# A change to a kernel

A Trainium2 kernel in raw Bass. Each change is traced through the code before it is run; then its result is given, and at the end why.

## The inputs

From the reference program:

~~~python
kernel_name = 'mk_adaln_d2_jaxref_r8_1db97b'
~~~

The reference program's inputs, by name, type and shape:

~~~text
L0_attn_x: float32 [32, 256, 128]
L0_attn_Wq: float32 [128, 128]
L0_attn_bq: float32 [128]
L0_attn_Wk: float32 [128, 128]
L0_attn_bk: float32 [128]
L0_attn_Wv: float32 [128, 128]
L0_attn_bv: float32 [128]
L0_attn_Wo: float32 [128, 128]
L0_attn_bo: float32 [128]
L0_attn_scale: float32 [1]
L0_ffn_router_w: float32 [8, 128]
L0_ffn_w_fc: float32 [8, 128, 512]
L0_ffn_b_fc: float32 [8, 512]
L0_ffn_w_proj: float32 [8, 512, 128]
L0_ffn_b_proj: float32 [8, 128]
L0_c: float32 [32, 128]
L0_wmod: float32 [128, 768]
L1_attn_Wq: float32 [128, 128]
L1_attn_Wk: float32 [128, 128]
L1_attn_Wv: float32 [128, 128]
L1_attn_Wo: float32 [128, 128]
L1_attn_lambda_q1: float32 [4]
L1_attn_lambda_k1: float32 [4]
L1_attn_lambda_q2: float32 [4]
L1_attn_lambda_k2: float32 [4]
L1_attn_subln_w: float32 [8]
L1_ffn_Wr: float32 [128, 8]
L1_ffn_br: float32 [8]
L1_ffn_W1: float32 [8, 128, 128]
L1_ffn_b1: float32 [8, 128]
L1_ffn_W2: float32 [8, 128, 128]
L1_ffn_b2: float32 [8, 128]
L1_c: float32 [32, 128]
L1_wmod: float32 [128, 768]
~~~

## The kernel

This version passes the check below. Parts that the changes do not touch are left out, as marked.

~~~python
from contextlib import ExitStack
import numpy as np
import concourse.bass as bass
from concourse import mybir
F32, BF16, I32 = mybir.dt.float32, mybir.dt.bfloat16, mybir.dt.int32
ALU, ACT, AX = mybir.AluOpType, mybir.ActivationFunctionType, mybir.AxisListType
P = 128
D = 128
T = 256
QB = T // P
NEXP = 8
HID = 512
EPS = 1e-5
NC8 = 8
PAIR = D // NC8
TERMS_K = [0, 1, 2, 0, 1, 0]
TERMS_Q = [0, 0, 0, 1, 1, 2]
NT = len(TERMS_K)
ROWS = NT * PAIR
BIG = -1e30
LAMBDA_INIT = float(0.8 - 0.6 * np.exp(-0.3 * 12))
HEADS = [2, 4]
HD = [8, 4]
GROUPS = [4, 8]
AUNITS = [12, 32]
SLOTS = 10
BUFS = 3
C_ID, C_LT, C_MA, C_MC, C_PERM, C_ROT, C_COS, C_SIN, C_HM = 0, 128, 256, 384, 512, 640, 768, 1024, 1280
C_TRI, C_REG, C_CAP, C_IOTA = 1286, 1350, 1358, 1366
def sizes(nb):
    tokens = nb * T
    tiles = 2 * tokens // P + NEXP - 1
    return tokens + P, tiles, tokens // NEXP, C_IOTA + tiles
# ... lines 34 to 52 left out
    which = (feat % 8) // 2
# ... lines 54 to 56 left out
    for L in range(2):
# ... lines 58 to 63 left out
    def __init__(self, sem, nb, n, by):
        self.sem, self.nb, self.n, self.by = sem, nb, n, by
    def at(self, L, b, k=None):
        done = (self.nb * self.n[0] if L else 0) + b * self.n[L] + (self.n[L] if k is None else k)
        return done * self.by
def wait(eng, event, L, b, k=None, own=None):
    value = event.at(L, b, k)
    if not isinstance(value, int) or value > 0:
        eng.wait_ge(event.sem, value)
        if own is not None and not isinstance(value, int):
            eng.sem_inc(own, 1)
def build(nc, NB, ins, out):
    ctx = ExitStack()
    with ctx:
        def sb(name, shape, dt=F32):
            return ctx.enter_context(nc.sbuf_tensor(name, shape, dt))
        def psum(name, cols):
            return ctx.enter_context(nc.psum_tensor(name, [P, cols], F32))
        def sem(name):
            return ctx.enter_context(nc.semaphore(name))
        def event(name, n0=1, n1=None, by=1):
            return Event(sem(name), NB, [n0, n0 if n1 is None else n1], by)
        X = sb("X", [P, NB * QB, D])
        REGION, TILES0, CAP, cols = sizes(NB)
        TPB = NB * QB
        CON = sb("CON", [P, cols])
        IDB = sb("IDB", [P, P], BF16)
        MAB = sb("MAB", [P, 4, P], BF16)
        MCB = sb("MCB", [P, 4, P], BF16)
        LTB = sb("LTB", [P, P], BF16)
        COSS, SINS = sb("COSS", [P, T]), sb("SINS", [P, T])
        WQP = sb("WQP", [P, 2, D])
        WKP = sb("WKP", [P, 2, D])
        WQR, WKR = sb("WQR", [P, D]), sb("WKR", [P, D])
        WVT, WOT = sb("WVT", [P, 2, D]), sb("WOT", [P, 2, D])
        BQK = sb("BQK", [P, 4])
        BVR = sb("BVR", [P, D])
        RWT = sb("RWT", [P, 3, NEXP])
        CA1T, SAT = sb("CA1T", [P, 2, 32]), sb("SAT", [P, 2, 32])
        LAMSEL = sb("LAMSEL", [P, 64])
        WSUB = sb("WSUB", [P, 8])
        NHALF = sb("NHALF", [P, 32])
        ST6, MV = sb("ST6", [P, 2, QB, 6]), sb("MV", [P, 2, QB, 2])
        RSTD, NMR = sb("RSTD", [P, 2, QB]), sb("NMR", [P, 2, QB])
        XN = sb("XN", [P, QB, D])
        HT = sb("HT", [P, T])
        T1, QK, RES = sb("T1", [P, 2, T]), sb("QK", [P, 2 * T]), sb("RES", [P, 2 * T])
        T2 = RES[:, :].rearrange("p (k t) -> p k t", k=2)
        PARTS = sb("PARTS", [P, 3, 2 * T], BF16)
        KU = sb("KU", [P, NC8, T], BF16)
        QS = sb("QS", [P, BUFS, NC8, T], BF16)
        KM = sb("KM", [P, BUFS, 4, NC8, T], BF16)
        VB = sb("VB", [P, BUFS, QB, 16, 32])
        MX = sb("MX", [P, QB * NC8 * 4])
        NM = sb("NM", [P, QB, 64], BF16)
        MTS = sb("MTS", [P, T], BF16)
        PT = sb("PT", [P, 4, 4 * T])
        OT = sb("OT", [P, 8, T])
        TOK = sb("TOK", [P, 8, QB, 4, 9])
        RS, RSL = sb("RS", [P, 64]), sb("RSL", [P, 64])
        TN = sb("TN", [P, 8, QB, 4, 8])
        AOU, SQ, AO = sb("AOU", [P, QB, D]), sb("SQ", [P, QB, D]), sb("AO", [P, QB, D])
        SS, RMS = sb("SS", [P, 32]), sb("RMS", [P, 32])
        AOT = sb("AOT", [P, T])
        MB = sb("MB", [P, 5, D])
        YG = sb("YG", [P, QB, D])
        H2 = sb("H2", [P, QB, D])
        H2T = sb("H2T", [P, T])
        GX = sb("GX", [P, QB, D])
        LG = sb("LG", [P, QB, NEXP])
        ONB = sb("ONB", [P, P], BF16)
        BRR = sb("BRR", [P, NEXP])
        CMP, EQ = sb("CMP", [P, QB, 64]), sb("EQ", [P, QB, 64])
        RK, OHS = sb("RK", [P, QB * NEXP]), sb("OHS", [P, QB, NEXP], BF16)
        OH = sb("OH", [P, TPB, 2, NEXP])
        OH1 = sb("OH1", [P, QB, NEXP])
        M1, L2, W = sb("M1", [P, QB]), sb("L2", [P, QB]), sb("W", [P, QB])
        LE, LX = sb("LE", [P, QB, NEXP]), sb("LX", [P, QB, NEXP])
        WALL = sb("WALL", [P, TPB, 2])
        SALL = sb("SALL", [P, TPB, 2])
        GALL = sb("GALL", [P, TPB])
        RC = sb("RC", [P, 2, NEXP])
        POS = sb("POS", [P, QB, NEXP])
        PO = sb("PO", [P, QB, 2, NEXP])
        PP, EO, KEEP = sb("PP", [P, QB]), sb("EO", [P, QB]), sb("KEEP", [P, QB])
        SIDX = sb("SIDX", [P, QB, 2], I32)
        SF = sb("SF", [P, QB])
        GI0, GI1 = sb("GI0", [P, TPB, 2], I32), sb("GI1", [P, TPB], I32)
        GIS = sb("GIS", [P, QB, 2], I32)
        GY = sb("GY", [P, QB, 2, D])
        GC = sb("GC", [P, QB, D])
        GBR = sb("GBR", [P, 2, D])
        CNT, NTI, NTF = sb("CNT", [P, NEXP]), sb("NTI", [P, NEXP], I32), sb("NTF", [P, NEXP])
        BT, ADJ = sb("BT", [P, NEXP]), sb("ADJ", [P, NEXP])
        BT8 = sb("BT8", [P, 64])
        CNTI = sb("CNTI", [1, NEXP], I32)
        TE, ROW = sb("TE", [1, TILES0], I32), sb("ROW", [1, TILES0], I32)
        LIM = sb("LIM", [1, 1])
        WFC = sb("WFC", [P, NEXP * HID])
        ONE3 = sb("ONE3", [3, P], BF16)
        B1T = RWT[:, 1, :]
        KMF = [KM[:, k, :, :, :].rearrange("p a b c -> p (a b c)").bitcast(F32) for k in range(3)]
        XIN = [KMF[0][:, D * k:D * k + D] for k in range(4)]
        XTT = [KMF[0][:, 512 + D * k:640 + D * k] for k in range(2)]
        HS = [KMF[0][:, 1024 + HID * k:1024 + HID * (k + 1)] for k in range(2)]
        WPR = [KMF[k][:, 2048:4096] for k in range(2)]
        OTF = OT[:, :, :].rearrange("p a t -> p (a t)")
        HTT = [OTF[:, HID * k:HID * (k + 1)] for k in range(2)]
        YO = [OTF[:, 1024 + D * k:1152 + D * k] for k in range(4)]
        BFP = QS[0:3, :, :, :].rearrange("p b c t -> p (b c t)")[:, 0:NEXP * (HID + D)]
        KMW, KMX = KMF[(NB - 3) % 3], KMF[(NB - 2) % 3]
        W1S, W2S, B2R = KMW[:, 0:1024], KMW[:, 1024:2048], KMW[:, 2048:3072]
        CW = min(512, CAP)
        KC = CW // P
        XC = [KMX[:, 512 * k:512 * k + CW] for k in range(4)]
        XCT = [KMX[:, 2048 + 512 * k:2048 + 512 * k + CW] for k in range(2)]
        HC = [KMX[:, 3072 + 512 * k:3072 + 512 * k + CW] for k in range(2)]
        YC = [OTF[:, 512 * k:512 * k + CW] for k in range(2)]
        CHUNKS = NEXP * CAP // CW
        WORK = PT[:, :, :].rearrange("p a t -> p (a t)")
        ZERO, ZFILL = OT[:, 0, 0:D], KMF[2][:, 2048:3072]
        AB = [psum(f"AB{i}", 512) for i in range(2)]
        CS = [psum(f"CS{i}", 1024) for i in range(2)]
        OB, MI = psum("OB", 512), psum("MI", 512)
        MIB = MI[:, :].bitcast(BF16)
        TURN = [MI, OB, AB[0], AB[1]]
        parts_dram = nc.dram_tensor("parts_dram", [BUFS, 2, 3, P, T], BF16, kind="Internal").ap()
        max_dram = nc.dram_tensor("max_dram", [BUFS, 64, T], BF16, kind="Internal").ap()
        xs0 = nc.dram_tensor("xs0", [NEXP * REGION, D], F32, kind="Internal").ap()
        ys0 = nc.dram_tensor("ys0", [TILES0 * P, D], F32, kind="Internal").ap()
        xs1 = nc.dram_tensor("xs1", [NEXP * CAP, D], F32, kind="Internal").ap()
        ys1 = nc.dram_tensor("ys1", [NEXP * CAP, D], F32, kind="Internal").ap()
        bias_dram = nc.dram_tensor("bias_dram", [3, NEXP * (HID + D)], BF16, kind="Internal").ap()
        mod_dram = nc.dram_tensor("mod_dram", [2, 32, 5, D], F32, kind="Internal").ap()
# ... lines 198 to 222 left out
        e_posps, e_pos, e_slot = event("e_posps"), event("e_pos", 3, 2), event("e_slot", 3, 9)
        e_sc, e_gx = event("e_sc", 4, 2, 16), event("e_gx", 0, 1)
        e_gis, e_gat, e_gbr = event("e_gis", 0, 1), event("e_gat", 0, 4, 16), event("e_gbr", 0, 1, 16)
        e_cmb, e_x2 = event("e_cmb", 0, 5), event("e_x2", 0, 1)
        e_h2T, e_h2t, e_lgps, e_lg = event("e_h2T"), event("e_h2t"), event("e_lgps"), event("e_lg")
        w_pool, w_pe, w_dve, w_sp = sem("w_pool"), sem("w_pe"), sem("w_dve"), sem("w_sp")
        s_ld, s_w, s_ones = sem("s_ld"), sem("s_w"), sem("s_ones")
# ... lines 230 to 242 left out
        IDF = CON[:, C_ID:C_ID + P]
        PERM, ROT = CON[:, C_PERM:C_PERM + P], CON[:, C_ROT:C_ROT + P]
        WRAW = KM[:, 0, :, :, :].rearrange("p a b c -> p (a b c)").bitcast(F32)
        wraw = [WRAW[:, k * D:(k + 1) * D] for k in range(8)]
        WMOD = [WRAW[:, 1024 + 768 * L:1024 + 768 * (L + 1)] for L in range(2)]
        S = KM[:, 1, :, :, :].rearrange("p a b c -> p (a b c)").bitcast(F32)
        CC = [S[0:32, 128 * L:128 * L + 128] for L in range(2)]
        CE = [S[0:32, 256 + 128 * L:384 + 128 * L] for L in range(2)]
        MODR = [S[0:32, 512 + 768 * L:512 + 768 * (L + 1)] for L in range(2)]
        ROWS_OUT = [S[0:32, 2048 + 640 * L:2048 + 640 * (L + 1)].rearrange("p (k d) -> p k d", d=D) for L in range(2)]
        S2 = KM[:, 2, :, :, :].rearrange("p a b c -> p (a b c)").bitcast(F32)
        SIGN = [S2[0:32, 256 * L:256 * (L + 1)].rearrange("p (k d) -> p k d", d=D) for L in range(2)]
        MAG = [S2[0:32, 512 + 256 * L:512 + 256 * (L + 1)].rearrange("p (k d) -> p k d", d=D) for L in range(2)]
        CT = [S2[:, 1024 + 32 * L:1056 + 32 * L] for L in range(2)]
        BRAW = S2[:, 1100:1102]
        BO32 = S2[0:32, 1152:1280]
        LMB = S2[:, 1300:1316]
        LMP = S2[:, 1320:1328]
        LMS = S2[:, 1330:1332]
        LMX = S2[:, 1334:1337]
        RWS = S2[0:8, 1344:1472]
        SCL = S2[:, 1480:1481]
        B1S = S2[0:8, 1500:1628]
        BW = NEXP * (HID + D) // P
        BIAS, BRES = S2[:, 1700:1700 + BW], S2[:, 1740:1740 + BW]
        BPARTS = S2[:, 1800:1800 + 3 * BW // 2].bitcast(BF16).rearrange("p (k w) -> p k w", k=3)
        SV_SILU, SV_LAM, SV_MOD = 6, 8, 24
# ... lines 270 to 272 left out
        def steps(eng, step):
            for i in range(-2, loop_first):
                step(i, i % 3)
            with eng.Fori(loop_first, loop_first + loop_steps - 2, 3) as i:
                for r in range(3):
                    step(i + r, (loop_first + r) % 3)
            for i in range(loop_first + loop_steps, NB + 2):
                step(i, i % 3)
        def stages(i):
            if not isinstance(i, int):
                return True, True, True, True, True
            return i + 2 < NB, 0 <= i + 1 < NB, 0 <= i < NB, 0 <= i - 1 < NB, 0 <= i - 2 < NB
        def chunk(L, s):
            per = [[0, 2, 4, 6, 8, 9, 10, 11, 12, 12], [0, 4, 8, 12, 16, 20, 23, 26, 29, 32]][L]
            return range(per[s], per[s + 1]) if s < 9 else range(0)
        def group_of(L, s):
            if L == 0:
                return s // 2 if s < 8 and s % 2 == 1 else None
            return s - 1 if 1 <= s < 9 else None
        def heads(L, G):
            return [(G, g) if L else (2 * G + g // 2, g % 2) for g in range(4)]
        loads = []
        TAB_CNT, TAB_ALL = 2, 26
# ... lines 296 to 311 left out
        def _(sp):
            def load(dst, src):
                sp.dma_start(dst, src).then_inc(s_ld, 16)
                loads.append(1)
# ... lines 316 to 363 left out
            def layer(L):
                J = HEADS[L]
                def step(i, ph):
                    s1, s2, s3, s4, s5 = stages(i)
                    if s3:
                        n = 2 * J * NC8
                        wait(sp, e_mts, L, i, own=w_sp)
                        wait(sp, e_min, L, i - 3)
                        sp.dma_start(max_dram[ph, 0:n, :], MTS[0:n, :]).then_inc(e_mout.sem, 16)
                        wait(sp, e_mout, L, i, own=w_sp)
                        wait(sp, e_cmm, L, i - 3, own=w_sp)
                        sp.dma_start(QS[ROWS:ROWS + 2 * J, ph, :, :].rearrange("p c t -> p (c t)"),
                                     max_dram[ph, 0:n, :].rearrange("(r c) t -> r (c t)", c=NC8)
                                     ).then_inc(e_min.sem, 16)
                    if s4:
                        b = i - 1
                        wait(sp, e_h2, L, b - 1, own=w_sp)
                        sp.dma_start(MB[:, :, :].rearrange("p k d -> p (k d)"),
                                     bcast_rows(mod_dram, L, b)).then_inc(e_mb.sem, 16)
                    if L and isinstance(i, int) and i == NB:
                        wait(sp, e_cmm, L, NB - 3)
                        wait(sp, e_amm, L, NB - 3)
                        for dst, w in ((W1S, "W1"), (W2S, "W2")):
                            sp.dma_start(dst.rearrange("p (e f) -> p e f", e=NEXP),
                                         ins[f"L1_ffn_{w}"].rearrange("e c f -> c e f")).then_inc(c_w, 16)
                        sp.dma_start(B2R, ins["L1_ffn_b2"].rearrange("e f -> (e f)").partition_broadcast(P)
                                     ).then_inc(c_w, 16)
                    if s1 and L:
                        load_gb(i + 3)
                    if s1:
                        b, o = i + 2, (ph + 2) % 3
                        wait(sp, e_split, L, b)
                        wait(sp, e_qs, L, b - 3)
                        wait(sp, e_ku, L, b - 3, own=w_sp)
                        for part in range(3):
                            sp.dma_start(parts_dram[o, :, part].rearrange("q p t -> p q t"),
                                         PARTS[:, part, :].rearrange("p (q t) -> p q t", q=2)
                                         ).then_inc(e_pout.sem, 16)
                        wait(sp, e_pout, L, b, own=w_sp)
                        wait(sp, e_km, L, b - 1, own=w_sp)
                        for t0, n in ((0, 3), (3, 2), (5, 1)):
                            src = parts_dram[o, 1, TERMS_K[t0]:TERMS_K[t0] + n]
                            sp.dma_start(KU[PAIR * t0:PAIR * (t0 + n), :, :].rearrange("p c t -> p (c t)"),
                                         src.rearrange("a (r c) t -> (a r) (c t)", c=NC8)).then_inc(e_ku.sem, 16)
                        wait(sp, e_cmm, L, b - 3)
                        wait(sp, e_amm, L, b - 3, own=w_sp)
                        for t in range(NT):
                            sp.dma_start(QS[PAIR * t:PAIR * (t + 1), o, :, :].rearrange("p c t -> p (c t)"),
                                         parts_dram[o, 0, TERMS_Q[t]].rearrange("(r c) t -> r (c t)", c=NC8)
                                         ).then_inc(e_qs.sem, 16)
                def load_gb(b):
                    if isinstance(b, int) and b >= NB:
                        return
                    wait(sp, e_x2, L, b - 1, own=w_sp)
                    sp.dma_start(GBR[:, 0, :], bcast_rows(mod_dram, 0, b, 4)).then_inc(e_gbr.sem, 16)
                if L:
                    load_gb(0)
                steps(sp, step)
            def bcast_rows(dram, L, b, k=None):
                row = dram[L, bass.ds(b, 1)] if not isinstance(b, int) else dram[L, b:b + 1]
                if k is not None:
                    row = row[:, k:k + 1, :]
                return row.rearrange("b k d -> b (k d)").to_broadcast([P, (5 if k is None else 1) * D])
            layer(0)
            sp.wait_ge(e_cmm.sem, e_cmm.at(0, NB - 1))
            sp.wait_ge(s_bld, 96)
            sp.dma_start(BFP, bias_dram[:, :]).then_inc(s_bfp, 16)
            sp.wait_ge(s_tab, TAB_CNT)
            for e in range(NEXP):
                n = sp.value_load(CNTI[0:1, e:e + 1], min_val=0, max_val=NB * T)
                sp.dma_start(xs0[bass.ds(n + e * REGION, P), :], ZERO).then_inc(s_tail, 16)
            sp.wait_ge(s_tab, TAB_ALL)
            sp.wait_ge(s_tail, 16 * NEXP)
            sp.wait_ge(e_sc.sem, e_sc.at(0, NB - 1))
            def tile_load(t, r):
                if not isinstance(t, int) or t >= 4:
                    sp.wait_ge(f_xT, t - 3)
                row = sp.value_load(ROW[0:1, bass.ds(t, 1)], min_val=0, max_val=(NEXP - 1) * REGION + NB * T)
                sp.dma_start(XIN[r], xs0[bass.ds(row, P), :]).then_inc(f_x[r], 16)
            def tile_store(t, r):
                sp.wait_ge(f_yo, t + 1)
                sp.dma_start(ys0[bass.ds(t * P, P), :], YO[r]).then_inc(f_st[r], 16)
            for t in range(4):
                tile_load(t, t)
# ... lines 448 to 456 left out
            layer(1)
            sp.wait_ge(e_sc.sem, e_sc.at(1, NB - 1))
            sp.wait_ge(e_cmm.sem, e_cmm.at(1, NB - 1))
            for k in range(CHUNKS + 4):
                if k >= 4:
# ... lines 462 to 470 left out
            for b in range(NB + 1):
# ... lines 472 to 475 left out
                if b >= 1:
                    sp.wait_ge(o_a, b)
                    sp.dma_start(out[b - 1].rearrange("(q p) d -> p q d", p=P),
                                 X[:, QB * (b - 1):QB * b, :]).then_inc(o_st, 16)
            sp.wait_ge(o_st, 16 * NB)
        N_LD = 16 * len(loads)
        @block.scalar
        def _(act):
            act.wait_ge(s_ld, N_LD)
            for L in range(2):
                nc.scalar.activation(CE[L], CC[L], ACT.Exp, scale=-1.0).then_inc(s_sa, 1)
            n = 0
            outs = [(WQP[:, 0, :], D), (WKP[:, 0, :], D), (WVT[:, 0, :], D), (WOT[:, 0, :], D),
                    (WQP[:, 1, :], D), (WKP[:, 1, :], D), (WVT[:, 1, :], D), (WOT[:, 1, :], D),
                    (WQR[:, :], D), (WKR[:, :], D), (BQK[:, :], 4), (RWT[:, 0:2, :].rearrange("p a e -> p (a e)"), 2 * NEXP)]
            for k, (dst, w) in enumerate(outs):
                act.wait_ge(s_mm, k + 1)
                if k == 4:
                    nc.scalar.activation(dst, TURN[k % 4][:, 0:w], ACT.Copy, scale=float(HD[1]) ** -0.5).then_inc(s_ev, 1)
                else:
                    nc.scalar.activation(dst, TURN[k % 4][:, 0:w], ACT.Copy).then_inc(s_ev, 1)
            for L in range(2):
                act.wait_ge(s_mm, 13 + 3 * L)
                nc.scalar.activation(CT[L], TURN[(12 + 3 * L) % 4][:, 0:32], ACT.Copy).then_inc(s_ev, 1)
                for h in range(2):
                    act.wait_ge(s_mm, 14 + 3 * L + h)
                    nc.scalar.activation(MODR[L][:, 384 * h:384 * h + 384], TURN[(13 + 3 * L + h) % 4][0:32, 0:384], ACT.Copy
                                         ).then_inc(s_ev, 1)
            for k in range(4):
                act.wait_ge(s_mm, 19 + k)
                dst = (SAT if k % 2 == 0 else CA1T)[:, k // 2, :]
                nc.scalar.activation(dst, TURN[(18 + k) % 4][:, 0:32], ACT.Copy).then_inc(s_ev, 1)
            act.wait_ge(s_sv, SV_LAM)
            nc.scalar.activation(LMX[:, 0:2], LMS, ACT.Exp).then_inc(s_sa, 1)
            def layer(L):
                def step(i, ph):
                    s1, s2, s3, s4, s5 = stages(i)
                    for s in range(SLOTS):
                        if s4 and s < GROUPS[L] // 4:
                            tok(i - 1, 2 * s)
                            if s == 0:
                                tok(i - 1, 1)
# ... lines 518 to 537 left out
                        if s1 and s == 3 and L == 1:
                            wait(act, e_qkps, L, i + 2)
                            wait(act, e_split, L, i + 1)
                            nc.scalar.activation(QK[:, :], MI[:, :], ACT.Copy).then_inc(e_qk.sem, 1)
                        if s4 and s == 7:
                            wait(act, e_aoT, L, i - 1)
                            wait(act, e_y, L, i - 2)
                            nc.scalar.activation(AOT[:, :], MI[:, 0:T], ACT.Copy).then_inc(e_aot.sem, 1)
                        if s1 and s == 5 and L == 1:
                            b = i + 2
                            wait(act, e_vps, L, b)
                            wait(act, e_pv, L, b - 3)
                            nc.scalar.activation(VB[:, (ph + 2) % 3, :, :, 0:8],
                                                 MI[:, 0:T].rearrange("p (q h d) -> p q h d", q=QB, d=8),
                                                 ACT.Copy).then_inc(e_v.sem, 1)
                        if s5 and s == 4:
                            wait(act, e_h2T, L, i - 2)
                            wait(act, e_lgps, L, i - 3)
                            nc.scalar.activation(H2T[:, :], MI[:, 0:T], ACT.Copy).then_inc(e_h2t.sem, 1)
                        if s1 and s == 4 - L:
                            wait(act, e_qk, L, i + 2)
                            wait(act, e_pout, L, i + 1)
                            nc.scalar.activation(PARTS[:, 0, :], QK[:, :], ACT.Copy).then_inc(e_split.sem, 1)
                        if s5 and s == 8:
                            b = i - 2
                            wait(act, e_wt, L, b)
                            wait(act, e_gate, L, b - 1)
                            src, dst = (L2[:, :], W[:, :]) if L == 0 else (LE[:, :, :], LX[:, :, :])
                            nc.scalar.activation(dst, src, ACT.Exp).then_inc(e_wexp.sem, 1)
                        if s1 and s == 5 - L:
                            wait(act, e_split, L, i + 2, 2)
                            nc.scalar.activation(PARTS[:, 1, :], RES[:, :], ACT.Copy).then_inc(e_split.sem, 1)
                        if s2 and s == 9:
                            wait(act, e_nmT, L, i + 1)
                            wait(act, e_mout, L, i)
                            n = 2 * HEADS[L] * NC8
                            nc.scalar.activation(MTS[0:n, :], MIB[0:n, 0:T], ACT.Copy).then_inc(e_mts.sem, 1)
                        G = group_of(L, s)
                        if s3 and G is not None:
# ... lines 577 to 594 left out
                def tok(b, r):
                    wait(act, e_otT, L, b, r + 1)
                    wait(act, e_tn if L else e_ao, L, b - 1)
                    nc.scalar.activation(TOK[:, 2 * r:2 * r + 2, :, :, :].rearrange("p a q g d -> p (a q g) d"),
                                         MI[:, :].rearrange("p (x d) -> p x d", d=32)[:, :, 0:9], ACT.Copy
                                         ).then_inc(e_tok.sem, 1)
                def normed(dst, b, q, which):
                    return nc.scalar.activation(dst, X[:, bass.ds(b * QB + q, 1), :].rearrange("p a d -> p (a d)"),
                                                ACT.Identity, scale=RSTD[:, which, q:q + 1],
                                                bias=NMR[:, which, q:q + 1])
                def evac(i, r):
                    wait(act, e_pv, L, i, 2 * r + 2)
                    wait(act, e_otT, L, i - 1)
                    nc.scalar.activation(OT[:, 2 * r:2 * r + 2, :].rearrange("p g t -> p (g t)"), OB[:, :], ACT.Copy
                                         ).then_inc(e_ot.sem, 1)
                steps(act, step)
            layer(0)
            def gelu(t, r):
                act.wait_ge(f_h, t + 1)
                if not isinstance(t, int) or t >= 2:
                    act.wait_ge(f_hT, t - 1)
                nc.scalar.activation(HS[r % 2], AB[r % 2][:, :], ACT.Gelu_apprx_tanh).then_inc(f_g, 1)
            tile_loop(act, gelu, lambda t, r: None)
            layer(1)
            for k in range(CHUNKS + 1):
                if k < CHUNKS:
                    act.wait_ge(c_xT, k + 1)
                    if k >= 2:
                        act.wait_ge(c_h, k - 1)
                    nc.scalar.activation(XCT[k % 2], AB[k % 2][:, 0:CW], ACT.Copy).then_inc(c_xt, 1)
                if k >= 1:
                    n = k - 1
# ... lines 627 to 633 left out
        def _(pe):
# ... lines 635 to 637 left out
            def turn(rows, lo, hi, lhsT, rhs):
                if n[0] >= 4:
                    pe.wait_ge(s_ev, n[0] - 3)
                n[0] += 1
                return mm(TURN[(n[0] - 1) % 4][0:rows, lo:hi], lhsT, rhs, start=True, stop=True)
# ... lines 643 to 663 left out
            def layer(L):
                J = HEADS[L]
                def max_unit(b, o, u):
                    bank = AB[u % 2]
                    wait(pe, e_amax, L, b, u - 1)
                    if L == 1:
                        q, c, j = u // 16, u // 2 % 8, 2 * (u % 2)
                        mm(bank[:, :].rearrange("p (j t) -> p j t", j=2), QS[0:ROWS, o, c, q * P:q * P + P],
                           KM[0:ROWS, o, j:j + 2, c, :], start=True, stop=True).then_inc(e_amm.sem, 1)
                    elif u < 4:
                        for h in range(2):
                            mm(bank[:, 256 * h:256 * h + 256].rearrange("p (j t) -> p j t", j=2),
                               QS[0:ROWS, o, 2 * u + h, 0:P], KM[0:ROWS, o, 0:2, 2 * u + h, 0:P],
                               start=(h == 0), stop=False, skip_group_check=True)
                        mm(bank[:, :].rearrange("p (j t) -> p j t", j=4), IDB[:, :], MAB[:, :, :],
                           start=False, stop=True, skip_group_check=True).then_inc(e_amm.sem, 1)
                    else:
                        v = bank[:, :].rearrange("p (j t) -> p j t", j=2)
                        mm(v, QS[0:ROWS, o, u - 4, P:T], KM[0:ROWS, o, 0:2, u - 4, :],
                           start=True, stop=False, skip_group_check=True)
                        mm(v[:, :, P:T], IDB[:, :], MAB[:, 0:2, :],
                           start=False, stop=True, skip_group_check=True).then_inc(e_amm.sem, 1)
                def scores(b, o, G, kb):
                    n = 2 * G + kb
                    wait(pe, e_exp, L, b, n - 1)
                    w = T if L or kb == 0 else P
                    per_bank = 512 // w
                    for g, (c, j) in enumerate(heads(L, G)):
                        first = g % per_bank == 0
                        last = L == 1 and g == 3
                        m = mm(CS[n % 2][:, g * w:g * w + w], KM[:, o, j, c, kb * P:kb * P + P],
                               QS[:, o, c, T - w:T], start=first, stop=bool(L), skip_group_check=True)
                    if L == 0:
                        for bank in range(4 // per_bank):
                            v = CS[n % 2][:, 512 * bank:512 * bank + 512].rearrange("p (g t) -> p g t", t=w)
                            m = mm(v[:, :, 0:P], IDB[:, :], MCB[:, 0:per_bank, :],
                                   start=False, stop=True, skip_group_check=True)
                    m.then_inc(e_cmm.sem, 1)
                def values(b, o, G):
                    wait(pe, e_exp, L, b, 2 * G + 2)
                    if G % 2 == 0:
                        wait(pe, e_ot, L, b, G // 2)
                    for kb in range(2):
                        w = T if L or kb == 0 else P
                        for g, (c, j) in enumerate(heads(L, G)):
                            head = 2 * c + (j // 2 if L else j)
                            m = mm(OB[32 * g:32 * g + 32, (G % 2) * T + T - w:(G % 2) * T + T],
                                   VB[:, o, kb, head, :], PT[:, (2 * G + kb) % 4, g * w:g * w + w],
                                   start=(kb == 0), stop=(kb == 1), skip_group_check=True)
                    m.then_inc(e_pv.sem, 1)
                def step(i, ph):
# ... lines 715 to 717 left out
                    def bank_free():
                        if free[0]:
                            wait(pe, free[0][0], L, free[0][1], free[0][2])
                    def uses(event, b, k=None):
                        free[0] = (event, b, k)
                    def turn_out(r):
                        bank_free()
                        wait(pe, e_ot, L, i - 1, r + 1)
                        for x in range(4):
                            m = nc.tensor.transpose(MI[:, P * x:P * x + P],
                                                    OT[:, 2 * r + x // 2, P * (x % 2):P * (x % 2) + P], IDF)
                        m.then_inc(e_otT.sem, 1)
                        uses(e_tok, i - 1, r + 1)
                    pending = None
                    for s in range(SLOTS):
                        if s4 and s < GROUPS[L] // 4:
                            turn_out(2 * s)
                        G = group_of(L, s) if s3 else None
# ... lines 736 to 745 left out
                            scores(i, ph, G, 0)
                        for u in units[0:2]:
                            max_unit(i + 1, (ph + 1) % 3, u)
                        if G is not None:
                            scores(i, ph, G, 1)
                        if s4 and s < GROUPS[L] // 4:
                            turn_out(2 * s + 1)
                        if s1 and s == 1 + L:
# ... lines 754 to 821 left out
                                m = nc.tensor.transpose(MIB[0:n, P * q:P * q + P], NM[:, q, 0:n], IDB[:, :])
                            m.then_inc(e_nmT.sem, 1)
                            uses(e_mts, i + 1)
                        for u in units[2:]:
                            max_unit(i + 1, (ph + 1) % 3, u)
                        if G is not None:
                            if pending is not None:
# ... lines 829 to 836 left out
            def ahead(t, r):
                pe.wait_ge(f_x[r], 4 * (t - r) + 16)
                if not isinstance(t, int) or t >= 1:
                    pe.wait_ge(f_xt, t)
                nc.tensor.transpose(MI[:, 0:P], XIN[r], IDF).then_inc(f_xT, 1)
            def hidden(t, r, e):
                pe.wait_ge(f_xt, t + 1)
                if not isinstance(t, int) or t >= 2:
                    pe.wait_ge(f_g, t - 1)
                mm(AB[r % 2][:, :], XTT[r % 2], WFC[:, bass.ds(e * HID, HID)], start=True, stop=False)
                mm(AB[r % 2][:, :], ONE3[:, :], BFP[:, bass.ds(e * HID, HID)], start=False, stop=True
                   ).then_inc(f_h, 1)
            def turned(t, r):
                pe.wait_ge(f_g, t + 1)
                if not isinstance(t, int) or t >= 1:
                    pe.wait_ge(f_ht, t)
                for k in range(4):
                    m = nc.tensor.transpose(CS[0][:, P * k:P * k + P], HS[r % 2][:, P * k:P * k + P], IDF)
                m.then_inc(f_hT, 1)
            def project(t, r, e):
                pe.wait_ge(f_ht, t + 1)
                if not isinstance(t, int) or t >= 1:
                    pe.wait_ge(f_yo, t)
                for k in range(4):
                    mm(OB[:, 0:D], HTT[r % 2][:, P * k:P * k + P], WPR[k // 2][:, bass.ds((e + k % 2 * NEXP) * D, D)],
                       start=(k == 0), stop=False)
                mm(OB[:, 0:D], ONE3[:, :], BFP[:, bass.ds(e * D + NEXP * HID, D)], start=False, stop=True
                   ).then_inc(f_y, 1)
            def expert(t):
                return pe.value_load(TE[0:1, bass.ds(t, 1)], min_val=0, max_val=NEXP - 1)
            ahead(0, 0)
            hidden(0, 0, expert(0))
            ahead(1, 1)
            def tile(t, r, before):
                own = expert(t)
                turned(t - 1, (r + 3) % 4)
                hidden(t, r, own)
                project(t - 1, (r + 3) % 4, before)
                ahead(t + 1, (r + 1) % 4)
                return own
            loops = (TILES0 - 2) // 4
            with pe.Fori(1, 1 + 4 * loops - 3, 4) as i:
                before = expert(i - 1)
                for r in range(4):
                    before = tile(i + r, (1 + r) % 4, before)
            for t in range(1 + 4 * loops, TILES0 - 1):
                tile(t, t % 4, expert(t - 1))
            t = TILES0 - 1
            turned(t - 1, (t - 1) % 4)
            hidden(t, t % 4, expert(t))
# ... lines 887 to 918 left out
        def _(dve):
# ... lines 920 to 930 left out
            def link(ins):
                ins.then_inc(s_sv, 1)
                c[0] += 1
                dve.wait_ge(s_sv, c[0])
# ... lines 935 to 949 left out
            for L in range(2):
# ... lines 951 to 955 left out
                R = ROWS_OUT[L]
# ... lines 957 to 982 left out
            def tables():
                n = [0]
                def table(ins):
                    ins.then_inc(s_tab, 1)
                    n[0] += 1
                    dve.wait_ge(s_tab, n[0])
                wait(dve, e_pos, 0, NB - 1)
                table(v.memset(ZERO, 0.0))
                table(v.tensor_copy(CNTI[:, :], RC[0:1, 0, :]))
# ... lines 992 to 1001 left out
                A = KMF[0][0:1, 0:TILES0 * NEXP].rearrange("p (t e) -> p t e", e=NEXP)
# ... lines 1003 to 1007 left out
                TEF, TBF = OT[0:1, 4, 0:TILES0], OT[0:1, 5, 0:TILES0]
# ... lines 1009 to 1019 left out
                OHT = WORK[:, 0:TPB * 2 * NEXP].rearrange("p (t e) -> p t e", e=NEXP)
                table(v.tensor_tensor(OHT, OH[:, :, :, :].rearrange("p t k e -> p (t k) e"),
                                      ADJ[:, :].unsqueeze(1).to_broadcast([P, TPB * 2, NEXP]), ALU.mult))
                SH = WORK[:, TPB * 16:TPB * 18]
# ... lines 1024 to 1027 left out
            def layer(L):
                J = HEADS[L]
                MXv = MX[:, 0:QB * NC8 * J].rearrange("p (q c j) -> p q c j", q=QB, c=NC8)
                def stats(b, which, e_in, e_a, e_b, free, part):
                    if part == 0:
                        if e_in is not None:
                            wait(dve, e_in, L, b)
                        wait(dve, free, L, b - 1, own=w_dve)
                        for q in range(QB):
                            v.bn_stats(ST6[:, which, q, :], X[:, bass.ds(b * QB + q, 1), :].rearrange(
                                "p a d -> p (a d)")).then_inc(e_a.sem, 1)
                        return
                    wait(dve, e_a, L, b, own=w_dve)
                    for q in range(QB):
                        v.bn_aggr(MV[:, which, q, :], ST6[:, which, q, :]).then_inc(e_b.sem, 1)
                def step(i, ph):
                    s1, s2, s3, s4, s5 = stages(i)
                    if L == 0 and isinstance(i, int) and i == 1:
                        dve.wait_ge(s_x, 16 * (NB // 4 - 1))
                    for s in range(SLOTS):
                        units = list(chunk(L, s)) if s2 else []
                        for k in range(4):
                            for u in units[k:k + 1]:
                                maxima(i + 1, u)
                            between(i, ph, s, k)
                        if s2 and s == 8:
                            b = i + 1
                            wait(dve, e_amax, L, b)
                            wait(dve, e_nmT, L, b - 1)
                            NMv = NM[:, :, 0:2 * J * NC8].rearrange("p q (a j c) -> p q a j c", a=2, j=J)
                            v.tensor_scalar(NMv[:, :, 0].rearrange("p q j c -> p q c j"), MXv, -1.0, None, ALU.mult
                                            ).then_inc(e_nm.sem, 1)
                            wait(dve, e_nm, L, b, 1)
                            for q in range(QB):
                                v.scalar_tensor_tensor(NMv[:, q, 1].rearrange("p j c -> p c j"), MXv[:, q], -1.0,
                                                       NMv[:, q, 0].rearrange("p j c -> p c j"), ALU.mult,
                                                       ALU.subtract).then_inc(e_nm.sem, 1)
                def between(i, ph, s, k):
# ... lines 1066 to 1120 left out
                                        ).then_inc(e_yg.sem, 1)
                    if s5 and (s, k) == (9, 1):
                        place(i - 2, 1)
                    if s1 and (s, k) in (((9, 2), (9, 3)) if L == 0 else ((7, 1), (7, 3), (8, 1), (8, 3))):
                        b, o = i + 2, (ph + 2) % 3
                        j = (s - 7) * 2 + k // 2 if L else k - 2
                        if j == 0:
                            wait(dve, e_ku, L, b)
                            wait(dve, e_cmm, L, b - 3)
# ... lines 1130 to 1147 left out
                def route(b, s, k):
# ... lines 1149 to 1203 left out
                    if L == 0 and (s, k) == (8, 0):
                        wait(dve, e_wt, L, b, 3)
                        v.tensor_tensor(L2[:, :], L2[:, :], M1[:, :], ALU.subtract).then_inc(e_wt.sem, 1)
                def place(b, part):
                    tiles = bass.ds(b * QB, QB)
                    if part:
                        place_rows(b, tiles)
                        return
                    wait(dve, e_posps, L, b)
                    wait(dve, e_pos, L, b - 1)
                    v.tensor_tensor(POS[:, :, :], MI[:, 0:QB * NEXP].rearrange("p (q e) -> p q e", q=QB),
                                    RC[:, L, :].unsqueeze(1).to_broadcast([P, QB, NEXP]), ALU.add
                                    ).then_inc(e_pos.sem, 1)
                    wait(dve, e_pos, L, b, 1)
                    v.tensor_tensor(RC[:, L, :], RC[:, L, :], MI[:, QB * NEXP:(QB + 1) * NEXP], ALU.add
                                    ).then_inc(e_pos.sem, 1)
                def place_rows(b, tiles):
                    wait(dve, e_sc, L, b - 1)
                    if L == 0:
# ... lines 1223 to 1236 left out
                        wait(dve, e_gate, L, b, 1)
                        v.reciprocal(WALL[:, tiles, 0], M1[:, :]).then_inc(e_gate.sem, 1)
                        wait(dve, e_gate, L, b, 2)
                        v.tensor_tensor(WALL[:, tiles, 1], WALL[:, tiles, 0], W[:, :], ALU.mult
# ... lines 1241 to 1262 left out
                    wait(dve, e_gx, L, b - 1)
                    v.tensor_tensor(GALL[:, tiles], M1[:, :], KEEP[:, :], ALU.mult).then_inc(e_gate2.sem, 1)
                def combine(b, part):
                    if part == 0:
                        wait(dve, e_gat, L, b)
                        for q in range(QB):
                            v.tensor_scalar(GC[:, q, :], GY[:, q, 0, :],
                                            WALL[:, bass.ds(b * QB + q, 1), 0], None, ALU.mult).then_inc(e_cmb.sem, 1)
                    elif part == 1:
                        for q in range(QB):
                            wait(dve, e_cmb, L, b, q + 1)
                            v.scalar_tensor_tensor(GC[:, q, :], GY[:, q, 1, :], WALL[:, bass.ds(b * QB + q, 1), 1],
                                                   GC[:, q, :], ALU.mult, ALU.add).then_inc(e_cmb.sem, 1)
                    elif part == 2:
                        wait(dve, e_gbr, L, b)
                        wait(dve, e_cmb, L, b, 4)
                        v.tensor_tensor(GC[:, :, :], GC[:, :, :], GBR[:, 0, :].unsqueeze(1).to_broadcast([P, QB, D]),
                                        ALU.mult).then_inc(e_cmb.sem, 1)
                    else:
                        wait(dve, e_cmb, L, b)
                        v.tensor_tensor(X[:, bass.ds(b * QB, QB), :], X[:, bass.ds(b * QB, QB), :], GC[:, :, :],
                                        ALU.add).then_inc(e_x2.sem, 1)
                steps(dve, step)
            layer(0)
            tables()
            dve.wait_ge(s_tail, 16 * NEXP)
            def tile_out(t, r):
                dve.wait_ge(f_hT, t + 1)
                if not isinstance(t, int) or t >= 2:
                    dve.wait_ge(f_y, t - 1)
                v.tensor_copy(HTT[r % 2], CS[0][:, 0:HID]).then_inc(f_ht, 1)
                dve.wait_ge(f_y, t + 1)
                if not isinstance(t, int) or t >= 4:
                    dve.wait_ge(f_st[r], 4 * (t - r))
                v.tensor_copy(YO[r], OB[:, 0:D]).then_inc(f_yo, 1)
            def tile_in(t, r):
                dve.wait_ge(f_xT, t + 1)
                if not isinstance(t, int) or t >= 2:
                    dve.wait_ge(f_h, t - 1)
                v.tensor_copy(XTT[r % 2], MI[:, 0:P]).then_inc(f_xt, 1)
# ... lines 1303 to 1314 left out
            for b in range(NB):
# ... lines 1316 to 1322 left out
                v.tensor_tensor(X[:, QB * b:QB * b + QB, :], X[:, QB * b:QB * b + QB, :],
                                GC[:, :, :] if b % 2 else YG[:, :, :], ALU.add).then_inc(o_a, 1)
        @block.gpsimd
        def _(pool):
# ... lines 1327 to 1336 left out
            def layer(L):
                J, NG = HEADS[L], GROUPS[L]
                def rstd(b, which, e_ag, e_a, e_b):
                    wait(pool, e_ag, L, b, own=w_pool)
                    g.tensor_scalar(RSTD[:, which, :], MV[:, which, :, 1], EPS, None, ALU.add).then_inc(e_a.sem, 1)
                    wait(pool, e_a, L, b, own=w_pool)
                    g.tensor_tensor(RSTD[:, which, :], RSTD[:, which, :], NHALF[:, 0:QB], ALU.pow
                                    ).then_inc(e_b.sem, 1)
                    wait(pool, e_b, L, b, 1, own=w_pool)
                    g.tensor_tensor(NMR[:, which, :], MV[:, which, :, 0], RSTD[:, which, :], ALU.mult
                                    ).then_inc(e_b.sem, 1)
                    wait(pool, e_b, L, b, 2, own=w_pool)
                    g.tensor_scalar(NMR[:, which, :], NMR[:, which, :], -1.0, None, ALU.mult).then_inc(e_b.sem, 1)
                def step(i, ph):
                    s1, s2, s3, s4, s5 = stages(i)
                    if s1:
# ... lines 1353 to 1455 left out
                def gather(b):
                    if isinstance(b, int) and b >= NB:
                        return
                    wait(pool, e_x2, L, b - 1, own=w_pool)
                    g.tensor_copy(GIS[:, :, :], GI0[:, bass.ds(b * QB, QB), :]).then_inc(e_gis.sem, 1)
                    wait(pool, e_gis, L, b, own=w_pool)
                    for q in range(QB):
                        for k in range(2):
                            g.indirect_dma_start(GY[:, q, k, :], None, ys0[:, :],
                                                 bass.IndirectOffsetOnAxis(GIS[:, q, k:k + 1], 0),
                                                 bounds_check=TILES0 * P - 1, oob_is_err=False
                                                 ).then_inc(e_gat.sem, 16)
                if L:
                    gather(0)
# ... lines 1470 to 1472 left out
            for r in range(4):
                pool.wait_ge(f_st[r], 16 * len(range(r, TILES0, 4)))
            layer(1)
            for r in range(2):
# ... lines 1477 to 1484 left out
_INS = (["L0_attn_x", "L0_c", "L0_wmod", "L1_c", "L1_wmod", "L0_attn_scale", "L1_attn_subln_w"]
# ... lines 1486 to 1489 left out
def kernel(**inputs):
# ... lines 1491 to 1497 left out
    for name in _INS + ["const"]:
        a = constants(nb) if name == "const" else _np.ascontiguousarray(inputs[name])
        arrays[f"in_{name}"] = a
        ins[name] = nc.dram_tensor(f"in_{name}", a.shape, _mybir.dt.from_np(a.dtype), kind="ExternalInput").ap()
    out = nc.dram_tensor("out_x", (nb, T, D), F32, kind="ExternalOutput").ap()
# ... lines 1503 to 1506 left out
~~~

## The check

Each version is built for the chip and then run in the instruction-level simulator with its race detector on. The run must end, and the outputs must be finite and agree with the reference within bounds. A version can fail by a data race, a semaphore race, a deadlock, NaN or inf, wrong values, a read of memory that it has not written, or a refusal by the build. The simulator fills memory that was never written with NaN and refuses most reads of bytes that still belong to an earlier tile.

## Change 1, to the kernel above

~~~diff
--- before.py
+++ after.py
@@ -283,7 +283,7 @@
                 return True, True, True, True, True
             return i + 2 < NB, 0 <= i + 1 < NB, 0 <= i < NB, 0 <= i - 1 < NB, 0 <= i - 2 < NB
         def chunk(L, s):
-            per = [[0, 2, 4, 6, 8, 9, 10, 11, 12, 12], [0, 4, 8, 12, 16, 20, 23, 26, 29, 32]][L]
+            per = [[0, 2, 4, 6, 8, 9, 10, 11, 12, 12], [0, 4, 8, 12, 16, 20, 24, 27, 30, 32]][L]
             return range(per[s], per[s + 1]) if s < 9 else range(0)
         def group_of(L, s):
             if L == 0:
@@ -511,6 +511,8 @@
                 def step(i, ph):
                     s1, s2, s3, s4, s5 = stages(i)
                     for s in range(SLOTS):
+                        if s == 0 and L == 1 and isinstance(i, int) and i == -2:
+                            weigh(i + 2)
                         if s4 and s < GROUPS[L] // 4:
                             tok(i - 1, 2 * s)
                             if s == 0:
@@ -558,6 +560,8 @@
                             wait(act, e_qk, L, i + 2)
                             wait(act, e_pout, L, i + 1)
                             nc.scalar.activation(PARTS[:, 0, :], QK[:, :], ACT.Copy).then_inc(e_split.sem, 1)
+                        if s == 9 and L == 1 and (not isinstance(i, int) or i + 3 < NB):
+                            weigh(i + 3)
                         if s5 and s == 8:
                             b = i - 2
                             wait(act, e_wt, L, b)
@@ -598,6 +602,12 @@
                     nc.scalar.activation(TOK[:, 2 * r:2 * r + 2, :, :, :].rearrange("p a q g d -> p (a q g) d"),
                                          MI[:, :].rearrange("p (x d) -> p x d", d=32)[:, :, 0:9], ACT.Copy
                                          ).then_inc(e_tok.sem, 1)
+                def weigh(b):
+                    wait(act, e_gat, L, b)
+                    wait(act, e_x2, L, b - 1)
+                    for q in range(QB):
+                        nc.scalar.activation(GC[:, q, :], GY[:, q, 0, :], ACT.Copy,
+                                             scale=WALL[:, bass.ds(b * QB + q, 1), 0]).then_inc(e_cmb.sem, 1)
                 def normed(dst, b, q, which):
                     return nc.scalar.activation(dst, X[:, bass.ds(b * QB + q, 1), :].rearrange("p a d -> p (a d)"),
                                                 ACT.Identity, scale=RSTD[:, which, q:q + 1],
@@ -746,8 +756,6 @@
                             scores(i, ph, G, 0)
                         for u in units[0:2]:
                             max_unit(i + 1, (ph + 1) % 3, u)
-                        if G is not None:
-                            scores(i, ph, G, 1)
                         if s4 and s < GROUPS[L] // 4:
                             turn_out(2 * s + 1)
                         if s1 and s == 1 + L:
@@ -822,6 +830,8 @@
                                 m = nc.tensor.transpose(MIB[0:n, P * q:P * q + P], NM[:, q, 0:n], IDB[:, :])
                             m.then_inc(e_nmT.sem, 1)
                             uses(e_mts, i + 1)
+                        if G is not None:
+                            scores(i, ph, G, 1)
                         for u in units[2:]:
                             max_unit(i + 1, (ph + 1) % 3, u)
                         if G is not None:
@@ -871,16 +881,17 @@
                 own = expert(t)
                 turned(t - 1, (r + 3) % 4)
                 hidden(t, r, own)
-                project(t - 1, (r + 3) % 4, before)
+                project(t - 1, (r + 3) % 4, expert(t - 1) if before is None else before)
                 ahead(t + 1, (r + 1) % 4)
                 return own
-            loops = (TILES0 - 2) // 4
-            with pe.Fori(1, 1 + 4 * loops - 3, 4) as i:
-                before = expert(i - 1)
-                for r in range(4):
+            loops = (TILES0 - 2) // 8
+            with pe.Fori(1, 1 + 8 * loops - 7, 8) as i:
+                before = None
+                for r in range(8):
                     before = tile(i + r, (1 + r) % 4, before)
-            for t in range(1 + 4 * loops, TILES0 - 1):
-                tile(t, t % 4, expert(t - 1))
+            before = None
+            for t in range(1 + 8 * loops, TILES0 - 1):
+                before = tile(t, t % 4, before)
             t = TILES0 - 1
             turned(t - 1, (t - 1) % 4)
             hidden(t, t % 4, expert(t))
@@ -1263,12 +1274,7 @@
                     wait(dve, e_gx, L, b - 1)
                     v.tensor_tensor(GALL[:, tiles], M1[:, :], KEEP[:, :], ALU.mult).then_inc(e_gate2.sem, 1)
                 def combine(b, part):
-                    if part == 0:
-                        wait(dve, e_gat, L, b)
-                        for q in range(QB):
-                            v.tensor_scalar(GC[:, q, :], GY[:, q, 0, :],
-                                            WALL[:, bass.ds(b * QB + q, 1), 0], None, ALU.mult).then_inc(e_cmb.sem, 1)
-                    elif part == 1:
+                    if part == 1:
                         for q in range(QB):
                             wait(dve, e_cmb, L, b, q + 1)
                             v.scalar_tensor_tensor(GC[:, q, :], GY[:, q, 1, :], WALL[:, bass.ds(b * QB + q, 1), 1],
@@ -1278,7 +1284,7 @@
                         wait(dve, e_cmb, L, b, 4)
                         v.tensor_tensor(GC[:, :, :], GC[:, :, :], GBR[:, 0, :].unsqueeze(1).to_broadcast([P, QB, D]),
                                         ALU.mult).then_inc(e_cmb.sem, 1)
-                    else:
+                    elif part == 3:
                         wait(dve, e_cmb, L, b)
                         v.tensor_tensor(X[:, bass.ds(b * QB, QB), :], X[:, bass.ds(b * QB, QB), :], GC[:, :, :],
                                         ALU.add).then_inc(e_x2.sem, 1)
~~~

### Trace

1. The hunks in order.
 - `chunk`, layer 1: the table becomes `[0,4,8,12,16,20,24,27,30,32]`. It sets which `max_unit` and `maxima` indices run in which slot (banks `AB`).
 - ACT `step`: `weigh(0)` at `i == -2, s == 0`, and `weigh(i + 3)` at `s == 9`.
 - ACT `weigh`: waits `e_gat` and `e_x2`, reads `GY[:, q, 0]` and `WALL`, writes `GC`, increments `e_cmb`.
 - PE `step`: `scores(i, ph, G, 1)` moves from before `turn_out(2s+1)` to just before `units[2:]` (banks `CS`, semaphores `e_exp`, `e_cmm`).
 - PE expert loop: unrolled by 8, with `before = None` on the first tile.
 - DVE `combine`: part 0 is removed with its `e_gat` wait, and the last arm becomes `part == 3`.

2. Chunk table. The slot sizes are 4,4,4,4,4,4,3,3,2, total 32. DVE runs `for k in range(4)` over `units[k:k+1]`, so four units fit. PE and DVE both take units in ascending order. `wait(pe, e_amax, L, b, u - 1)` frees bank `u % 2` after unit u-2, whatever the slot. At s == 8 DVE waits for all of `e_amax` after its last two units. Closed.

3. Moved `scores(..., 1)`. Does it disturb a PSUM group or a bank? It writes `CS[n % 2]` with `start=first`. The work it now follows is in `MI` or `AB`: `turn_out` in `MI`, the `nmT` transposes in `MIB`, `max_unit` in `AB`. Its own wait `e_exp` at n-1 moves with it. PE completes matmuls in program order, so the count of `e_cmm` is unchanged: kb 0, then kb 1.

4. Could the move close a cycle? PE now meets the `MI` waits of the slot before it issues kb = 1. The printed ACT copies of `MI` in a slot (`tok`, `e_qk`, `e_aot`, `e_v`, `e_h2t`, `e_mts`) stand before the `if s3 and G is not None` arm, which presumably holds the exponentials. A copy needed within slot s therefore does not sit behind the kb 1 exponential of slot s. The `MI` jobs of lines 754 to 821 are left out. No cycle follows from the printed lines.

5. Expert loop. `TILES0 = 4*NB + 7`. With NB = 16 as an example, that is 71, so `loops = 69 // 8 = 8`. `Fori(1, 58, 8)` gives i = 1, 9, ..., 57, which covers t = 1..64. The tail is `range(65, 70)`, t = 65..69, and then t = 70. In the loop `t % 4 = (1 + r) % 4`, since i is 1 mod 4. At r = 7 the slot is 0 and t = i + 7 is 0 mod 4. Closed for slots.

6. Is the expert for `project(t-1)` right? On the first tile of each trip `before` is None, so `expert(t - 1)` is loaded. Afterwards `before` is the returned `own` of t-1. The tail restarts from None at t = 65 and loads `expert(64)`. `TE` is not written during the loop by any printed line. More loaded values are live across the unrolled body, but only two at a time are used. The register budget is not stated. Left open, small.

7. Which blocks get `weigh`? `weigh(0)` comes at i = -2, then i = -2 gives b = 1, and so on; the integer guard `i + 3 < NB` ends at b = NB-1. For a symbolic i no guard applies, but `load_gb(i + 3)` in SP is also unguarded for a symbolic i, so the loop range already has to keep i + 3 inside. Each block is weighed once. Part 0 in DVE is now a no-op under `if part == 1`.

8. Do the buffers of `weigh` hold? `GY` is complete after `wait(act, e_gat, L, b)`: four DMAs of 16 for block b, the full count. `GC` of block b-1 was last read by part 3, which increments `e_x2`, and `wait(act, e_x2, L, b - 1)` covers it. In `gather`, `GY` is refilled only after pool waits for `e_x2`. `WALL` was written in layer 0 and is read long after the scatters and the expert pass. The scale operand has shape [P, 1], a per-partition scale, which the Trainium skill's ScalarE page allows.

9. Does `weigh(i + 3)` at s == 9 stall for ever? It needs `e_x2` of block i+2, which is DVE's part 3 in step i, and the gather of i+3, which pool issues after the same event. The call sites in `between` and in pool's `step` are left out. No printed line makes either wait for ACT work behind s == 9.

10. DVE lost its `e_gat` wait. Part 1 at q = 0 does `wait(dve, e_cmb, L, b, 1)`. For b = 0 that is value 1, and only ACT's first increment can reach it. ACT had seen the full `e_gat`, so `GY[:, 0, 1]` and `GY[:, 1, 1]` have landed. Closed for `GY`.

11. Part 1 at q = 1 does `wait(dve, e_cmb, L, b, 2)`. Who can make `e_cmb` 2? In the old code both part 0 increments were on DVE ahead of part 1, and they came first in its FIFO. Now ACT issues A0 (writes `GC[:, 0]`, +1) and A1 (writes `GC[:, 1]`, +1), while DVE issues D0 (reads and writes `GC[:, 0]`, +1) after value 1.
 - Schedule X: A0, A1, D0. Value 2 means that A1 is done.
 - Schedule Y: A0, D0, A1. Value 2 means that D0 is done and A1 is still in flight.
 Nothing printed orders D0 after A1. D0 needs only value 1, and A1 waits on nothing of DVE's part 1.

12. Could another wait put DVE behind A1? For b = 0, step i = -2, only `s1` is true. `weigh(0)` is the first ACT instruction pair of the layer's step, and DVE's combine of block 0 precedes the statistics of that block. No printed ACT result of that step is needed by DVE before it. The exact call slot in `between` is left out, but the maxima and the exponentials do not run at i = -2 at all. For a middle block, b = i + 3 is weighed at the end of step i and combined in step i + 1. That is later, but distance in program text is not an order between two engines.

13. Consequence. The wait for 5b+2 can be met by A1 or by D0. If D0 meets it, `scalar_tensor_tensor` on `GC[:, 1, :]` reads and writes what A1 is writing. Part 2 waits for 4, which needs A0, A1, D0 and D1 together, so that wait is sound by count. Part 3 waits for 5, also sound. Only the q = 1 wait is ambiguous.

14. Weighing. The chunk table, the moved scores and the unrolled loop close on printed lines, apart from a small register doubt. The certain fault is `e_cmb`: two engines increment it with no order between ACT's second increment and DVE's third, and a wait stands on the value between them. The ambiguity exists at block 0 on every schedule, and it is a question of which increment met the wait. The data conflict on `GC[:, 1, :]` is its result and the second way it may be named. The forecast is a report of a semaphore race at the first combine of layer 1.

Verdict before the run: it fails with a semaphore race (chance of passing: 10 in 100).

### Result

The version failed with a semaphore race.

~~~text
SemaphoreRace: DVE (I-11433) waits for semaphore $171 e_cmb >= 2, which can be met by Activation (I-2415) (incremented it to 2) and also by DVE (I-11431) (incremented it to 3): on hardware the wait may pass after either.
~~~

## Trying a fix

Step 11 of the trace found this fault: Activation's I-2415 and DVE's I-11431 can each meet `e_cmb` >= 2 at I-11433. Both `weigh` increments must be counted before DVE adds its own, so the wait for 2 moves ahead of part 1's loop.

~~~diff
--- before.py
+++ after.py
@@ -1276,6 +1276,6 @@
                 def combine(b, part):
                     if part == 1:
+                        wait(dve, e_cmb, L, b, 2)
                         for q in range(QB):
-                            wait(dve, e_cmb, L, b, q + 1)
                             v.scalar_tensor_tensor(GC[:, q, :], GY[:, q, 1, :], WALL[:, bass.ds(b * QB + q, 1), 1],
                                                    GC[:, q, :], ALU.mult, ALU.add).then_inc(e_cmb.sem, 1)
~~~

Both increments that the wait counts now come from Activation, and DVE's first increment is ordered after that wait. Part 2 still counts four and part 3 five; the next `weigh` waits for `e_x2`. Both halves of `GC` are written before part 1 reads them. No new cycle shows, since `weigh` needs nothing of part 1 of its own block. The left-out calls and the moved scores may still hide a fault, but a pass is likely. Chance of passing: 84 in 100.

The patched version passed the check.

The pass confirms that the hoisted wait for 2 removes the semaphore race; the patched version was not run on a chip. It is a cure: both counted increments are ACT's, and DVE's own come after the wait. It gives up the overlap of ACT's second write with DVE's first instruction. "Both `weigh` increments must be counted before DVE adds its own" is too strong: by the rule below, waiting for 1, then 3, also orders the halves; that form was not run. No hunk was tested alone.

## Why change 1 failed

The message reports a wait for 2 that ACT's second increment, which the wait counts, and a DVE increment, which it does not count, can each meet. An increment that a wait for at least a count does not include is safe when it is ordered after the wait or after the increments that the wait counts; here DVE's first is ordered after neither. Increments that the wait does count need no order among themselves.

In the passing kernel both part 0 increments and part 1 were on DVE. The Trainium skill's PSUM page calls VectorE's queue strict FIFO, so the first two increments were part 0's. The code of the failing version allows the early pass on a chip too, so wrong data in `GC[:, 1, :]` is possible there; not run.

The trace in hindsight. Step 11 decided it with "Nothing printed orders D0 after A1", and step 13's counts hold. One phrase of step 14 is false: "DVE's third" increment is part 2's, which waits for 4 and so comes after ACT's second. The increment that can stand in for ACT's second at the wait for 2 is DVE's first, D0. Step 4 rested on "presumably" for the left-out exponentials, steps 9 and 12 rested on unseen call sites, and step 6 left the register budget open. The patch leaves the moved scores, the chunk table and the unrolled loop as they were, so the pass of the patched version settles for the check that together these neither hang nor are refused by the build.

To carry over. When part of a producer chain moves to another engine but keeps its semaphore, check each wait on an intermediate value: if both engines increment it, an increment that the wait does not count, such as the consumer's own, may reach the value before the producer has finished, unless it is ordered after the wait or after the increments that the wait counts.
